# A change to a kernel

A Trainium2 kernel in raw Bass. Each change is traced through the code before it is run; then its result is given, and at the end why.

## The inputs

From the reference program:

~~~python
kernel_name = 'mk_prb_d1_jaxref_r8_83dc16'
~~~

The reference program's inputs, by name, type and shape:

~~~text
L0_attn_hidden_states: float32 [4, 1024, 256]
L0_attn_w_q: float32 [256, 256]
L0_attn_w_k: float32 [256, 256]
L0_attn_w_v: float32 [256, 256]
L0_attn_w_o: float32 [256, 256]
L0_attn_eg_w1: float32 [64, 256]
L0_attn_eg_b1: float32 [64]
L0_attn_eg_w2: float32 [1, 64]
L0_attn_eg_b2: float32 [1]
L0_attn_memory_gate: float32 [16]
L0_attn_fine_memories: float32 [4, 16, 16, 16]
L0_attn_fine_memory_norms: float32 [4, 16, 16]
L0_ffn_gate_weight: float32 [8, 256]
L0_ffn_w_gate: float32 [8, 176, 256]
L0_ffn_w_up: float32 [8, 176, 256]
L0_ffn_w_down: float32 [8, 256, 176]
L0_ffn_sw_gate: float32 [352, 256]
L0_ffn_sw_up: float32 [352, 256]
L0_ffn_sw_down: float32 [256, 352]
~~~

## The kernel

This version passes the check below. Parts that the changes do not touch are left out, as marked.

~~~python
import numpy as np
import concourse.bass as bass
from concourse import mybir
from collections import Counter
from contextlib import ExitStack
F32 = mybir.dt.float32
F32R = mybir.dt.float32r
BF16 = mybir.dt.bfloat16
I32 = mybir.dt.int32
ALU = mybir.AluOpType
ACT = mybir.ActivationFunctionType
AX = mybir.AxisListType
P = 128
B, SEQ, H = 4, 1024, 256
T = B * SEQ
NTA = T // P
NT = SEQ // P
NS = 2
ST = SEQ // NS
TS = ST // P
KC = H // P
NH, HD, NM = 16, 16, 4
HH = NH // KC
HE = HD + 1
VC = 32
E, F, FS = 8, 176, 352
TOP = 2
FC = F // 2
# ... lines 29 to 31 left out
NP = NH // 2
PP = NP // KC
MV = NM * (HD + 1) + HE
# ... lines 35 to 42 stand in the diff
NBLK = TOP * T // P + E - 1
UNROLL = 4
SLOTS = -(-(NBLK + 1) // UNROLL) * UNROLL
NI = SLOTS + 8
WUP = KC * E * 2 * F
WQKV = KC * 3 * H
W_PIECE, Q_PIECE = WUP // B, WQKV // B
D_PIECE = E * 2 * H // B
def places(nc, scope):
    def sb(name, shape, dt=F32):
        return scope.enter_context(nc.sbuf_tensor(name, shape, dt))
    def bank(name):
        return scope.enter_context(nc.psum_tensor(name, [P, 512], F32))
    def sem(name):
        return scope.enter_context(nc.semaphore(name))
# ... lines 58 to 62 left out
def chain(eng, done, before=0):
    links = [0]
    def link(ins):
        links[0] += 1
        ins.then_inc(done, 1)
        eng.wait_ge(done, before + links[0])
    return link, links
TOKEN_LINKS = 15
REGION = T + P
SCATTERED = 16 * TOP * NT
def tokens_phase(nc, d, c, w):
    with ExitStack() as scope:
        sb, bank, sem = places(nc, scope)
        by_tile = "p (t n) -> p t n"
        sq_old, sk_old = (c[n][:, :, :].rearrange("p k n -> p (k n)") for n in ("sqT", "skT"))
# ... lines 78 to 91 stand in the diff
            return [shared_w[:, at + i * size:at + (i + 1) * size]
                    .rearrange("p (k n) -> p k n", k=k) for i in range(2)]
# ... lines 94 to 108 left out
        mask = sb("mask", [P, NT + 1, E], BF16)
# ... lines 110 to 135 left out
        s_const, s_sw, s_swh, s_swl, s_pro = (
# ... lines 137 to 142 left out
        s_st, s_mv, s_rstd, s_xn = sem("t_st"), sem("t_mv"), sem("t_rstd"), sem("t_xn")
# ... lines 144 to 147 left out
        s_lgT, s_lg, s_mask, s_pre, s_pos, s_slot = (
# ... lines 149 to 151 left out
        s_wh, s_wl, s_dve, s_pool = sem("t_wh"), sem("t_wl"), sem("t_dve"), sem("t_pool")
# ... lines 153 to 180 left out
        def _(sp):
# ... lines 182 to 184 left out
            def tails():
                sp.wait_ge(s_tail, 1)
                sp.wait_ge(c["s_load"], (c["n_load"] - 1) * 16)
                for e in range(E):
                    at = sp.value_load(tail_i[0:1, e:e + 1], min_val=0, max_val=E * REGION - P)
# ... lines 190 to 234 left out
        def _(pe):
            pe.wait_ge(s_ident, 16)
            for it in range(B // 2):
                for u in range(2):
# ... lines 239 to 252 left out
                    def hidden(k):
# ... lines 254 to 357 left out
        def _(act):
# ... lines 359 to 361 left out
            def shared_high(n):
                st, parts = shared[n]
# ... lines 364 to 375 left out
            for it in range(B // 2):
                for u in range(2):
# ... lines 378 to 396 left out
                    def high(k):
# ... lines 398 to 445 left out
            for i, (what, j) in enumerate(EARLY):
                ps = (ps_g + ps_u)[i]
# ... lines 448 to 458 left out
        def _(dve):
# ... lines 460 to 465 left out
            def norm_stats(b, u, loaded):
# ... lines 467 to 469 left out
                for t in range(NT):
                    if b == 2 and t % TS == 0:
                        dve.wait_ge(s_first[t // TS], 16)
                    ins = dve.bn_stats(stats[:, t, :], x_in[u][:, t, :])
                ins.then_inc(s_st, 1)
                dve.wait_ge(s_st, b + 1)
# ... lines 476 to 480 left out
            def shared_low(n):
                st, parts = shared[n]
                dve.wait_ge(s_swh, n + 1)
                dve.tensor_tensor(parts[1], st, parts[0].bitcast(F32), ALU.subtract).then_inc(s_swl, 1)
            shared_low(0)
            shared_low(1)
# ... lines 487 to 492 stand in the diff
            table, tables = chain(dve, s_tab)
            def block_tables():
# ... lines 495 to 508 left out
                table(dve.tensor_scalar(blk[:, :], c["blk_row"][:, :], last1[:, 0:1], None, ALU.min))
# ... lines 510 to 532 left out
            def early_sums():
                for i, (what, j) in enumerate(EARLY):
                    to = c[{"q": "sqT", "k": "skT"}[what]][:, j, 0:ST]
# ... lines 536 to 546 left out
            for it in range(B // 2):
                for u in range(2):
# ... lines 549 to 587 left out
                        dve.tensor_scalar(c["alive"][:, :], c["nsum"][:, :], EPS, None, ALU.is_ge)
# ... lines 589 to 637 left out
                    for n, (part, st, size) in enumerate(pieces):
                        at = bass.ds((b - 2) * size, size)
# ... lines 640 to 659 left out
        def _(pool):
# ... lines 661 to 665 left out
            def scale_and_shift(b):
# ... lines 667 to 671 left out
                pool.tensor_tensor(shift[:, :], shift[:, :], rstd[:, :], ALU.mult).then_inc(s_rstd, 1)
            scale_and_shift(2)
            pool.wait_ge(c["s_load"], (c["n_load"] - 1) * 16)
            for it in range(B // 2):
                for u in range(2):
# ... lines 677 to 684 left out
                    for t in range(NT):
                        for k in range(TOP):
                            pool.indirect_dma_start(
                                d["rows"], bass.IndirectOffsetOnAxis(ap=slot_i[u][:, k, t:t + 1], axis=0),
                                xn[u][:, t, :], None).then_inc(s_sc[u], 16)
# ... lines 690 to 696 stand in the diff
        xg = [sb(f"xg{i}", [P, H]) for i in range(UNROLL)]
        xb = [[sb(f"xb{q}{i}", [P, KC, P], F32R) for i in range(2)] for q in range(2)]
        silu = [sb(f"silu2{q}", [P, F]) for q in range(2)]
# ... lines 700 to 708 left out
        s_ga = [sem(f"e_ga{i}") for i in range(UNROLL)]
# ... lines 710 to 712 left out
        s_dn, s_y, s_yst = sem("e_dn"), sem("e_y"), [sem(f"e_yst{q}") for q in range(2)]
# ... lines 714 to 725 stand in the diff
        def _(sp):
            def fetch(j, buf):
                at = sp.value_load(c["start"][0:1, j], min_val=0, max_val=E * REGION - P)
                sp.dma_start(xg[buf][:, :], d["rows"][bass.ds(at, P), :]).then_inc(s_ga[buf], 16)
# ... lines 730 to 752 left out
        def _(pe):
# ... lines 754 to 770 left out
            with pe.Fori(0, SLOTS // UNROLL) as it:
# ... lines 772 to 775 left out
                at = [columns(-2), columns(-1), columns(0)]
# ... lines 777 to 801 left out
        def _(act):
            def high_tokens(q):
                act.activation(xb[q][0][:, :, :], ps_x[q][:, 0:H].rearrange("p (k n) -> p k n", k=KC),
                               ACT.Copy).then_inc(s_xh, 1)
# ... lines 806 to 809 left out
            def blocks(it):
                for u in range(UNROLL):
                    n = it * UNROLL + (u + 4)
                    q, o = u % 2, (u - 1) % 2
                    act.wait_ge(s_up, n + 1)
                    act.activation(silu[q][:, :], ps_up[q][:, 0:F], ACT.Silu).then_inc(s_silu, 1)
                    act.wait_ge(s_xT, n + 3)
                    high_tokens(q)
                    act.wait_ge(s_hT, n)
# ... lines 819 to 833 stand in the diff
            link, _ = chain(dve, s_tab)
# ... lines 835 to 837 left out
                ins = (dve.tensor_scalar(hb[0][i][:, :, :], c["ident"][0:FC, :].unsqueeze(1).broadcast_to([FC, 2, P]),
                                       0.0, None, ALU.mult))
            ins.then_inc(s_init, 1)
            for j in range(2):
                dve.wait_ge(s_xh, 5 + j)
                dve.tensor_tensor(xb[j][1][:, :, :], ps_x[j][:, 0:H].rearrange("p (k n) -> p k n", k=KC),
                                  xb[j][0][:, :, :].bitcast(F32), ALU.subtract).then_inc(s_xl, 1)
# ... lines 845 to 848 left out
            with dve.Fori(0, SLOTS // UNROLL) as it:
                for u in range(UNROLL):
# ... lines 851 to 854 left out
                    dve.tensor_tensor(h_sb[q][:, :], ps_up[q][:, F:2 * F], silu[q][:, :],
                                      ALU.mult).then_inc(s_h, 1)
                    dve.wait_ge(s_xh, n + 3)
                    dve.tensor_tensor(xb[q][1][:, :, :], ps_x[q][:, 0:H].rearrange("p (k n) -> p k n", k=KC),
                                      xb[q][0][:, :, :].bitcast(F32), ALU.subtract).then_inc(s_xl, 1)
                    result(n, q, it * 32 + 16 + (16 if u >= 2 else 0))
                    dve.wait_ge(s_hh, n)
                    dve.tensor_tensor(hb[o][1][:, :, :], ps_h[o][0:FC, 0:2 * P].rearrange("p (k n) -> p k n", k=2),
                                      hb[o][0][:, :, :].bitcast(F32), ALU.subtract).then_inc(s_hl, 1)
            result(SLOTS + 4, 0, SLOTS * 8 + 16)
            dve.wait_ge(s_tables, 1)
            dve.tensor_copy(c["from"][:, :, :], c["slots"][:, :, :])
# ... lines 867 to 870 left out
        def _(pool):
            for signal, count in start_at:
                pool.sem_inc(signal, count)
# ... lines 874 to 881 stand in the diff
            sums_, tiny = (w_all[:, 4 * NTA * E + i * NTA:4 * NTA * E + (i + 1) * NTA] for i in range(2))
            per_slot = c["run"][:, :].unsqueeze(1).unsqueeze(1).broadcast_to([P, TOP, NTA, E])
# ... lines 884 to 899 left out
            link(pool.tensor_tensor(sums_, sums_, tiny, ALU.mult))
# ... lines 901 to 977 stand in the diff
            order.append(("mean", b, 0, 0))
        order += [("keys", b, t, 0), more[0], ("hidden", b, t, 0)]
# ... lines 980 to 982 left out
            order += [("norms", *tiles[i + 1], j) for j in range(NB3)]
# ... lines 984 to 994 left out
        if i:
            order.append(("outT", *tiles[i - 1], 0))
    order += [("fine", B, NT - 1, 0), ("fine", B, NT - 1, 1), ("oproj", B, NT - 2, 0), ("outT", B, NT - 1, 0),
              ("oproj", B, NT - 1, 0)]
    return [x for x in order if x]
# ... lines 1000 to 1006 stand in the diff
    with ExitStack() as scope:
        sb, bank_, sem = places(nc, scope)
# ... lines 1009 to 1024 stand in the diff
        elu_e = sb("elu_e", [P, 2, ST])
        qsum, qtot, qmean = c["qsum"], sb("qtot", [P, KC]), sb("qmean", [P, KC, P])
        mw, mw_m = sb("mw", [P, NP, NM, 2]), sb("mw_m", [P, 2, NP, 2])
        probs = sb("probs", [P, 4, 4, P])
        k_tok = sb("k_tok", [P, H])
        state = sb("state", [P, KC, HH * HE])
        den = sb("den", [P, NH])
        rn_of = [sb(f"rn{q}", [P, NP, NM + 1, 2]) for q in range(2)]
        local, coarseT = c["mem_rows"][:, NM * H:(NM + 1) * H], sb("coarseT", [P, KC, P])
# ... lines 1034 to 1036 left out
        rest = sb("rest", [P, H])
# ... lines 1038 to 1041 left out
        yg = [sb(f"yg{i}", [P, TOP, H]) for i in range(GATHERS)]
        tick_a = sb("tick_a", [P, 1])
# ... lines 1044 to 1050 stand in the diff
        s_x = c["s_x"]
        s_bx, s_out = ([sem(f"a_{n}{s}") for s in range(NS)] for n in ("bx", "out"))
        s_yc, s_ysum, s_sum = sem("a_yc"), sem("a_ysum"), sem("a_sum")
        ready = {name: sem(f"a_ps_{name}") for name in
                 ("xT", "q", "v", "mean", "k", "norms", "keys", "scores", "outT", "coarseT",
                  "hidden", "values", "local", "gate", "state", "oproj")}
# ... lines 1057 to 1065 stand in the diff
        s_coarse, s_coarseT, s_hid, s_e, s_prod = (
            sem("a_coarse"), sem("a_coarseT"), sem("a_hid"), sem("a_e"), sem("a_prod"))
        s_rest, s_att, s_attT = sem("a_rest"), sem("a_att"), sem("a_attT")
        a_batch = [
            (s_x, 16), (s_tick, NT), (s_qtot, 1), (s_yc, NT),
            (s_ysum, NT), (s_sum, NT), (s_xh, NS * KC), (s_xl, NS * KC), (s_v, NT),
            (s_elu, 2 * NS * KC), (s_sq, NS * KC), (s_sk, NS * KC), (s_qmean, 1), (s_mean, 1), (s_mx, 1),
# ... lines 1073 to 1081 stand in the diff
            "state": NT - 1, "oproj": NT}
# ... lines 1083 to 1090 stand in the diff
        def since(eng, signal, count):
            if count > given[signal.name]:
                eng.wait_ge(signal, count - given[signal.name])
# ... lines 1094 to 1108 left out
        def use_bank(pe, item):
            n = TURN[item]
            if n >= NR:
                name, b, m, j = RING[n - NR]
                since(pe, last_reader[name], read_count(b, name, m, j))
            return ring[n % NR]
# ... lines 1115 to 1119 left out
        def _(sp):
# ... lines 1121 to 1123 left out
            def half(s):
                return slice(s * TS, (s + 1) * TS)
            def load_base(b, s):
                since(sp, s_out[s], 16 * (b - 1))
                sp.dma_start(total[:, half(s), :], base_src[b - 1, :, half(s), :]).then_inc(s_bx[s], 16)
# ... lines 1129 to 1163 stand in the diff
                since(sp, s_out[s], 16 * B)
        @block.tensor
        def _(pe):
# ... lines 1167 to 1179 stand in the diff
                        since(pe, s_x, bb * 16 + 16)
                        for i in range(TS):
                            mm = pe.transpose(ps[:, i * P:(i + 1) * P],
                                              x_in[:, n * TS + i, j * P:(j + 1) * P], c["ident"][:, :])
                    elif what in ("q", "k"):
                        since(pe, s_xl, bb * NS * KC + (n + 1) * KC)
                        for kc in range(KC):
                            at = kc * 3 * H + (what == "k") * H + j * P
# ... lines 1188 to 1190 left out
                    elif what == "v":
                        since(pe, s_xl, bb * NS * KC + (t // TS + 1) * KC)
                        for kc in range(KC):
                            at = kc * 3 * H + 2 * H
                            mm = three(pe, ps[:, 0:H], [xT[i][:, kc, (t % TS) * P:(t % TS + 1) * P] for i in range(2)],
                                       [w["wqkv"][i][:, at:at + H] for i in range(2)], kc == 0, kc == KC - 1)
                    elif what == "mean":
                        since(pe, s_qmean, b + 1)
                        for m in range(KC):
# ... lines 1200 to 1226 stand in the diff
                        since(pe, s_att, b * NT + t + 1)
                        for m in range(KC):
                            mm = pe.transpose(ps[:, m * P:(m + 1) * P], att[:, m * P:(m + 1) * P], c["ident"][:, :])
# ... lines 1230 to 1244 left out
                    elif what == "values":
                        since(pe, s_v, b * NT + t + 1)
# ... lines 1247 to 1253 stand in the diff
                        if t:
                            since(pe, s_state, b * (NT - 1) + t)
                            for m in range(KC):
                                pe.matmul(ps[:, m * HH * HE:(m + 1) * HH * HE], sqT[:, m, tok], state[:, m, :],
# ... lines 1258 to 1266 stand in the diff
                        mm = pe.matmul(ps[:, 0:1], hid[:, :], c["w2"][:, :], start=True, stop=True)
                    elif what == "state":
# ... lines 1269 to 1274 left out
                                           skip_group_check=True)
                    mm.then_inc(ready[what], 1)
# ... lines 1277 to 1295 stand in the diff
                        continue
                    if what == "mexp":
# ... lines 1298 to 1300 left out
                    ps = bank(item)
                    since(act, ready[what], bb * stage_times[what] + nth(what, n, j))
                    if what == "xT":
                        since(act, ready["v"], bb * NT + n * TS)
                        act.activation(xT[0][:, j, :], ps[:, :], ACT.Copy).then_inc(s_xh, 1)
# ... lines 1306 to 1310 left out
                                       ACT.Relu).then_inc(s_elu, 1)
                    elif what == "v":
# ... lines 1313 to 1322 stand in the diff
                        act.activation(k_tok[:, :], ps[:, 0:H], ACT.Copy).then_inc(s_ktok, 1)
                    elif what == "outT":
                        since(act, ready["oproj"], b * NT + t - 1)
                        act.activation(attT[t % 2][:, :, :], ps[:, 0:H].rearrange("p (k n) -> p k n", k=KC),
                                       ACT.Copy).then_inc(s_attT, 1)
                        tile = (b - 1) * NT + t
                        rows = yg[tile % GATHERS]
                        act.wait_ge(s_ga[tile % GATHERS], 16 * TOP * (tile // GATHERS + 1))
                        for k in range(TOP):
                            ins = act.activation(rows[:, k, :], rows[:, k, :], ACT.Copy,
                                                 scale=c["cw"][:, k, tile:tile + 1])
                        ins.then_inc(s_yc, 1)
                    elif what == "coarseT":
                        since(act, ready["hidden"], b * NT + t)
                        act.activation(coarseT[:, :, :], ps[:, 0:H].rearrange("p (k n) -> p k n", k=KC),
                                       ACT.Copy).then_inc(s_coarseT, 1)
                    elif what == "hidden":
                        since(act, ready["gate"], b * NT + t)
                        act.activation(hid[:, :], ps[0:G1, 0:P], ACT.Relu, bias=c["b1"][:, 0:1]).then_inc(s_hid, 1)
# ... lines 1342 to 1345 left out
                    elif what == "gate":
                        since(act, s_rest, b * NT + t)
                        act.activation(e_t[:, 0:1], ps[:, 0:1], ACT.Tanh,
                                       bias=half_b2[:, 0:1], scale=0.5).then_inc(s_e, 1)
            walk(ATT_ORDER)
        @block.vector
        def _(dve):
# ... lines 1353 to 1365 left out
            def walk(items):
                link, _ = chain(dve, s_dve)
# ... lines 1368 to 1382 stand in the diff
                    if what == "xT":
                        since(dve, s_xh, bb * NS * KC + n * KC + j + 1)
                        dve.tensor_tensor(xT[1][:, j, :], ps[:, :], xT[0][:, j, :].bitcast(F32),
                                          ALU.subtract).then_inc(s_xl, 1)
                    elif what in ("q", "k"):
# ... lines 1388 to 1390 left out
                        if what == "q":
                            dve.scalar_tensor_tensor(sqT[:, j, sup], elu_e[:, i % 2, :], 1.0, sqT[:, j, sup],
                                                     ALU.min, ALU.add, accum_out=qsum[:, j, n:n + 1]
                                                     ).then_inc(s_sq, 1)
                            since(dve, s_sq, bb * NS * KC + n * KC + j + 1)
                        else:
                            dve.scalar_tensor_tensor(skT[:, j, sup], elu_e[:, i % 2, :], 1.0, skT[:, j, sup],
                                                     ALU.min, ALU.add).then_inc(s_sk, 1)
# ... lines 1399 to 1429 left out
                    elif what == "norms":
# ... lines 1431 to 1433 left out
                        both = with_mem[t % 2]
# ... lines 1435 to 1480 left out
                    elif what == "fine":
                        if j == 0:
                            since(dve, s_att, b * NT + t)
                        half = slice(j * PP, (j + 1) * PP)
# ... lines 1485 to 1494 left out
        def _(pool):
            def walk(items):
                link, _ = chain(pool, s_pool)
# ... lines 1498 to 1504 left out
                            bass.IndirectOffsetOnAxis(ap=c["from"][:, k, tile:tile + 1], axis=0)
# ... lines 1506 to 1508 left out
                for what, b, t, j in items:
                    if what == "outT":
# ... lines 1511 to 1513 left out
                        rows = yg[tile % GATHERS]
# ... lines 1515 to 1520 left out
                    elif what == "fine" and j == KC - 1:
# ... lines 1522 to 1527 left out
                        pool.tensor_tensor(att[:, :], att[:, :], rest[:, :], ALU.add).then_inc(s_att, 1)
            walk(ATT_ORDER)
def build(nc, d):
    d["rows"] = nc.dram_tensor("d_rows", (E * REGION, H), F32, kind="Internal").ap()
# ... lines 1532 to 1541 stand in the diff
                loads.append((t[:, :, :], d[name].rearrange("(k p) n -> p k n", p=P)))
            else:
                loads.append((t[:, :], d[name]))
        c["loads"], c["n_load"], c["s_load"] = loads, len(loads), sem("c_load")
        c["from"], c["cw"] = sb("from_row", [P, TOP, NTA], I32), sb("cw", [P, TOP, NTA])
# ... lines 1547 to 1554 stand in the diff
        w = {"wqkv": [sb(f"wqkv{i}", [P, WQKV], F32R) for i in range(2)]}
        with ExitStack() as experts:
            sb, _, _ = places(nc, experts)
            c["chosen"] = sb("chosen", [P, (TOP + 1) * NTA * E])
# ... lines 1559 to 1614 left out
    for name, rows in (("xn", T), ("base", T), ("grouped_y", (SLOTS + 1) * P)):
# ... lines 1616 to 1620 left out
~~~

## The check

Each version is built for the chip and then run in the instruction-level simulator with its race detector on. The run must end, and the outputs must be finite and agree with the reference within bounds. A version can fail by a data race, a semaphore race, a deadlock, NaN or inf, wrong values, a read of memory that it has not written, or a refusal by the build. The simulator fills memory that was never written with NaN and refuses most reads of bytes that still belong to an earlier tile.

## Change 1, to the kernel above

~~~diff
--- before.py
+++ after.py
@@ -35,8 +35,7 @@
 CF = NM * 2 * HD
 CC = CF + 2 * HD
 WN = CC + 2 * (NM + 1)
-BP = 512 // WN
-NB3 = -(-NP // BP)
+NB3 = PP
 SF = (P, P, FS - 2 * P)
 STEPS = ((0, 2), (1, 2), (0, 0), (0, 1), (1, 0), (1, 1))
 HSLOT = {(s, f): 3 if (s, f) == (1, 2) else f for s, f in STEPS}
@@ -78,14 +77,11 @@
         v_old = c["v1"][:, :, :, :].rearrange("p t h e -> p (t h e)")
         x_in = [x.rearrange(by_tile, t=NT) for x in (sk_old, v_old[:, 0:NT * H])]
         xn = [x.rearrange(by_tile, t=NT) for x in (sq_old, v_old[:, NT * H:])]
-        hT_size = (len(SF) + 1) * ST
-        q_old, k_old = (c[n][:, :, :].rearrange("p g n -> p (g n)") for n in ("q_half", "k_half"))
-        xT = [q_old[:, i * KC * SEQ:(i + 1) * KC * SEQ].rearrange("p (k n) -> p k n", k=KC) for i in range(2)]
-        hT = [k_old[:, i * hT_size:(i + 1) * hT_size].rearrange("p (f n) -> p f n", f=len(SF) + 1)
-              for i in range(2)]
-        silu, hf = (x[:, :, :] for x in c["parts"]["q"])
-        stage_d = c["parts"]["k"][0][0:FC, :, :].rearrange("p k n -> p (k n)")
-        stage_w, stage_q = c["mem_rows"][:, :], sb("stage_q", [P, Q_PIECE])
+        xT = [sb(f"xT{i}", [P, KC, SEQ], F32R) for i in range(2)]
+        hT = [sb(f"hT{i}", [P, len(SF) + 1, ST], F32R) for i in range(2)]
+        silu, hf = sb("silu", [P, KC, ST]), sb("hf", [P, KC, ST])
+        stage_d = sb("stage_d", [FC, D_PIECE])
+        stage_w, stage_q = c["mem_rows"][:, :], c["memory_or_stage"]
         n_sg, n_su, n_sd = KC * (FS + E), KC * FS, len(SF) * H
         shared_w = sb("shared_w", [P, 2 * (n_sg + n_su + n_sd)], F32R)
         def of_shared(at, size, k):
@@ -487,6 +483,8 @@
             def constants():
                 dve.wait_ge(c["s_load"], (c["n_load"] - 1) * 16)
                 dve.tensor_scalar(c["region"][:, :], c["region"][:, :], float(REGION) / T, None, ALU.mult)
+                dve.tensor_reduce(c["parity"][:, :], c["same_head"][:, :].rearrange("p (g r) -> p r g", r=2),
+                                  AX.X, ALU.add)
                 dve.tensor_copy(before_bf[:, :], c["before"][:, :]).then_inc(s_pro, 1)
                 dve.wait_ge(s_pro, 1)
                 dve.memset(c["before"][:, :], 1.0).then_inc(s_ones, 1)
@@ -690,7 +688,6 @@
                             if b < B and k:
                                 pool.wait_ge(s_sc[u], it * SCATTERED + 16 * TOP * (t + 1))
 TABLE_LINKS = 0
-MEMORY_AT = 10
 def experts_phase(nc, d, c, w):
     with ExitStack() as scope:
         sb, bank, sem = places(nc, scope)
@@ -714,12 +711,8 @@
         start_at = [(s_xT, 4), (s_xh, 4), (s_xl, 4), (s_up, 4), (s_silu, 4), (s_h, 4),
                     (s_hT, 3), (s_hh, 3), (s_hl, 3), (s_dn, 2), (s_y, 2)]
         grouped_y = d["grouped_y"].rearrange("(i p) c -> i p c", p=P)
-        mem = c["chosen"][:, 0:NP * MV].rearrange("p (g n) -> p g n", g=NP)
-        mem_high, mem_row = (x[:, :, :].rearrange("p k n -> p (k n)")[:, 0:NP * MV]
-                             .rearrange("p (g n) -> p g n", g=NP) for x in c["parts"]["q"])
-        lows = {"q": c["parts"]["q"][1][:, :, :], "k": sb("k_low", [P, KC, ST])[:, :, :]}
-        s_mem, s_tables, s_mdone, s_mhigh, s_high, s_pool, s_stack, s_zero = (
-            sem(f"e_{n}") for n in ("mem", "tables", "mdone", "mhigh", "high", "pool", "stack", "zero"))
+        raw = sb("raw", [P, KC, MV])
+        s_mem, s_tables, s_pool = (sem(f"e_{n}") for n in ("mem", "tables", "pool"))
         total_w = c["mem_rows"][:, NP * WN:NP * WN + NTA]
         block = scope.enter_context(nc.Block(no_gpsimd_drain=True))
         @block.sync
@@ -819,15 +812,7 @@
                     act.wait_ge(s_dn, n - 2)
                     act.activation(hb[o][0][:, :, :], ps_h[o][0:FC, 0:2 * P].rearrange("p (k n) -> p k n", k=2),
                                    ACT.Copy).then_inc(s_hh, 1)
-            blocks(0)
-            for what in ("q", "k"):
-                act.activation(c["parts"][what][0][:, :, :].bitcast(F32R),
-                               c[{"q": "sqT", "k": "skT"}[what]][:, :, 0:ST], ACT.Copy).then_inc(s_high, 1)
-            with act.Fori(1, MEMORY_AT) as it:
-                blocks(it)
-            act.wait_ge(s_mdone, 1)
-            act.activation(mem_high.bitcast(F32R), mem[:, :, :], ACT.Copy).then_inc(s_mhigh, 1)
-            with act.Fori(MEMORY_AT, SLOTS // UNROLL) as it:
+            with act.Fori(0, SLOTS // UNROLL) as it:
                 blocks(it)
         @block.vector
         def _(dve):
@@ -874,8 +859,6 @@
             for signal in s_yst:
                 pool.sem_inc(signal, 16)
             link, _ = chain(pool, s_pool)
-            halves = {"q": c["q_half"][:, :, :].bitcast(F32), "k": c["k_half"][:, :, :].bitcast(F32)}
-            sums = {"q": c["sqT"], "k": c["skT"]}
             w_all = c["mem_rows"]
             ex = w_all[:, 0:NTA * E].rearrange("p (t e) -> p t e", e=E)
             each = w_all[:, NTA * E:(TOP + 1) * NTA * E].rearrange("p (k t e) -> p k t e", k=TOP, e=E)
@@ -901,77 +884,59 @@
             link(pool.tensor_tensor(total_w, c["cw"][:, 0, :], c["cw"][:, 1, :], ALU.add))
             link(pool.tensor_tensor(total_w, total_w, sums_, ALU.add))
             pool.sem_inc(s_tables, 1)
-            for to, name in ((mem[:, :, 0:NM * HD], "mem"), (mem[:, :, NM * HD:NM * (HD + 1)], "mem_norms")):
-                pool.dma_start(to, d[name].rearrange("p (g n) -> p g n", g=NP)).then_inc(s_mem, 16)
-            link(pool.memset(lows["k"][0:16, 0, :], 0.0))
-            for r in range(2):
-                pool.dma_start(halves["q"][64 * r + 3 * HD:64 * (r + 1), :, :],
-                               lows["k"][0:16, 0, :].unsqueeze(1).broadcast_to([16, NP, ST])).then_inc(s_zero, 16)
-            pool.wait_ge(s_zero, 32)
-            for n, what in enumerate(("q", "k")):
-                pool.wait_ge(s_high, n + 1)
-                both = [c["parts"][what][0][:, :, :], lows[what]]
-                link(pool.tensor_tensor(both[1], sums[what][:, :, 0:ST], both[0], ALU.subtract))
-                for g in range(PP):
-                    for r in range(2):
-                        for slot, i in enumerate((0, 1, 0) if what == "q" else (0, 0, 1)):
-                            pool.dma_start(halves[what][64 * r + HD * slot:64 * r + HD * (slot + 1), g:NP:PP, :],
-                                           both[i][(2 * g + r) * HD:(2 * g + r + 1) * HD, :, :]
-                                           ).then_inc(s_stack, 16)
-            pool.wait_ge(s_stack, 16 * 3 * 2 * NP)
+            for q in range(PP):
+                for r in range(2):
+                    rows = slice((2 * q + r) * HD, (2 * q + r + 1) * HD)
+                    for at, n, name in ((0, NM * HD, "mem"), (NM * HD, NM, "mem_norms")):
+                        source = d[name].rearrange("p (g n) -> p g n", g=NP)[64 * r:64 * r + HD, q:NP:PP, :]
+                        pool.dma_start(raw[rows, :, at:at + n], source).then_inc(s_mem, 16)
             for t in range(NT):
                 link(pool.memset(c["v1"][:, t, :, HD:VC], 0.0))
             link(pool.memset(c["v1"][:, :, :, HD:HE], 1.0))
-            fine, norms_ = mem[:, :, 0:NM * HD], mem[:, :, NM * HD:NM * (HD + 1)]
-            coarse_m, coarse_n = mem[:, :, NM * (HD + 1):MV - 1], mem[:, :, MV - 1:MV]
-            pool.wait_ge(s_mem, 32)
+            fine, norms_ = raw[:, :, 0:NM * HD], raw[:, :, NM * HD:NM * (HD + 1)]
+            coarse_m, coarse_n = raw[:, :, NM * (HD + 1):MV - 1], raw[:, :, MV - 1:MV]
+            pool.wait_ge(s_mem, 16 * 2 * 2 * PP)
             link(pool.tensor_tensor(coarse_m, fine[:, :, 0:HD], fine[:, :, HD:2 * HD], ALU.add))
             link(pool.tensor_tensor(coarse_n, norms_[:, :, 0:1], norms_[:, :, 1:2], ALU.add))
             for i in range(2, NM):
                 link(pool.tensor_tensor(coarse_m, coarse_m, fine[:, :, i * HD:(i + 1) * HD], ALU.add))
                 link(pool.tensor_tensor(coarse_n, coarse_n, norms_[:, :, i:i + 1], ALU.add))
-            pool.tensor_tensor(coarse_m, coarse_m, c["alive"][:, NM:NM + 1].unsqueeze(2).broadcast_to([P, NP, HD]),
-                               ALU.mult).then_inc(s_mdone, 1)
-            pool.wait_ge(s_mhigh, 1)
-            link(pool.tensor_tensor(mem[:, :, :], mem[:, :, :], mem_high, ALU.subtract))
-            mem_rows = c["mem_rows"][:, 0:NP * WN].rearrange("p (g w) -> p g w", g=NP)
-            of_fine = mem_rows[:, :, 0:CF].rearrange("p g (n r e) -> p g n r e", r=2, e=HD)
-            of_norms = mem_rows[:, :, CC:WN].rearrange("p g (n r) -> p g n r", r=2)
+            link(pool.tensor_tensor(coarse_m, coarse_m, c["alive"][:, NM:NM + 1].unsqueeze(2).broadcast_to([P, KC, HD]),
+                                    ALU.mult))
+            memory = c["memory"]
+            of_fine = memory[:, :, 0:CF].rearrange("p k (n r e) -> p k n r e", r=2, e=HD)
+            of_norms = memory[:, :, CC:WN].rearrange("p k (n r) -> p k n r", r=2)
             for r in range(2):
                 to = [(of_fine[:, :, n, r, :], slice(n * HD, (n + 1) * HD)) for n in range(NM)]
-                to += [(mem_rows[:, :, CF + r * HD:CF + (r + 1) * HD], slice(NM * (HD + 1), MV - 1)),
+                to += [(memory[:, :, CF + r * HD:CF + (r + 1) * HD], slice(NM * (HD + 1), MV - 1)),
                        (of_norms[:, :, 0:NM, r], slice(NM * HD, NM * (HD + 1))),
                        (of_norms[:, :, NM:NM + 1, r], slice(MV - 1, MV))]
                 for out, z in to:
-                    link(pool.tensor_tensor(out, mem_high[:, :, z],
-                                            c["hi_of"][:, r:r + 1].unsqueeze(2).broadcast_to([P, NP, z.stop - z.start]),
+                    link(pool.tensor_tensor(out, raw[:, :, z],
+                                            c["parity"][:, r:r + 1].unsqueeze(2).broadcast_to([P, KC, z.stop - z.start]),
                                             ALU.mult))
-                link(pool.tensor_tensor(mem_row, mem[:, :, :],
-                                        c["lo_of"][:, r:r + 1].unsqueeze(2).broadcast_to([P, NP, MV]), ALU.mult))
-                for out, z in to:
-                    link(pool.tensor_tensor(out, out, mem_row[:, :, z], ALU.add))
 def attention_order():
-    order = [("xT", 1, 1, 0), ("xT", 1, 1, 1)] + [("norms", 1, 0, j) for j in range(NB3)]
+    order = [("mask", 1, 0, 0), ("mask", 1, 0, 1), ("xT", 1, 1, 0), ("xT", 1, 1, 1)] + [("norms", 1, 0, j) for j in range(NB3)]
     tiles = [(b, t) for b in range(1, B + 1) for t in range(NT)]
     for i, (b, t) in enumerate(tiles):
-        fill = {0: [("k", b, 1, 0), ("split", b, 1, 0), None, ("k", b, 1, 1), ("split", b, 1, 1)],
+        fill = {0: [("k", b, 1, 0), ("k", b, 1, 1), None, ("mask", b, 1, 0), ("mask", b, 1, 1)],
                 1: [None, None, ("v", b, 4, 0)],
                 2: [None, ("v", b, 5, 0), ("v", b, 6, 0)],
                 3: [None, None, ("v", b, 7, 0)]}.get(t, [])
         if b < B:
             a = b + 1
             fill = {3: [None, None, ("v", b, 7, 0), ("xT", a, 0, 0), ("xT", a, 0, 1)],
-                    4: [("q", a, 0, 0), ("q", a, 0, 1), ("split", a, 0, 0), ("k", a, 0, 0), None],
-                    5: [("k", a, 0, 1), ("split", a, 0, 1), ("v", a, 0, 0)],
+                    4: [("q", a, 0, 0), ("q", a, 0, 1), ("k", a, 0, 0)],
+                    5: [("k", a, 0, 1), None, ("v", a, 0, 0), ("mask", a, 0, 0), ("mask", a, 0, 1)],
                     6: [("v", a, 1, 0), ("v", a, 2, 0), ("v", a, 3, 0)],
                     7: [("xT", a, 1, 0), ("xT", a, 1, 1), None, ("q", a, 1, 0), ("q", a, 1, 1)]}.get(t, fill)
         more = fill + [None] * 5
-        order += [("scores", b, t, 0), ("scores", b, t, 1)]
+        order += [("scores", b, t, j) for j in range(2)]
+        if i:
+            order.append(("fine", *tiles[i - 1], 0))
+        order += [("scores", b, t, j) for j in range(2, 4)] + [("coarseT", b, t, 0)]
         if not i:
             order += [("q", 1, 1, 0), ("q", 1, 1, 1)]
-        if i:
-            order.append(("fine", *tiles[i - 1], 0))
-        order += [("coarseT", b, t, 0), ("scores", b, t, 2), ("scores", b, t, 3)]
         if i:
             order.append(("fine", *tiles[i - 1], 1))
         if t == 0:
@@ -1000,7 +965,7 @@
 ATT_ORDER = attention_order()
 NR = 7
 GATHERS = 3
-NO_BANK = ("weights", "mexp", "split", "fine", "rest", "fold", "state")
+NO_BANK = ("weights", "mexp", "mask", "fine", "rest", "fold", "state")
 RING = [x for x in ATT_ORDER if x[0] not in NO_BANK]
 TURN = {use: n for n, use in enumerate(RING)}
 def attention_phase(nc, d, c, w):
@@ -1009,16 +974,12 @@
         x_in = c["x_in"]
         xT = [sb(f"a_xT{i}", [P, KC, ST], F32R) for i in range(2)]
         sqT, skT, v1, alive = (c[n] for n in ("sqT", "skT", "v1", "alive"))
-        mem_st = sb("mem_st", [P, NP, WN], F32R)
-        parts = {"q": c["parts"]["q"], "k": c["parts"]["k"] + [sb("k_part1", [P, KC, ST])]}
+        masked = [sb(f"masked{r}", [P, KC, SEQ]) for r in range(2)]
         pick = c["ident"][:, :].rearrange("p (i n) -> p i n", n=VC)[:, :, 0:HE]
         keep, gate = c["keep"], sb("gate_s", [P, NH])
         half_b2 = sb("half_b2", [P, 1])
         over_keep, half_gate = sb("over_keep", [P, NH]), sb("half_gate", [P, NH])
         ones = c["before"]
-        st = {what: [c[f"{what}_half"][:, :, :], sb(f"{what}_st1", [P, NP, ST], F32R)[:, :, :]]
-              for what in ("q", "k")}
-        part_of = {what: [x[:, :, :].bitcast(F32R) for x in parts[what]] for what in ("q", "k")}
         valT = sb("valT", [P, 4, P])
         with_mem = [sb(f"with_mem{q}", [P, NP, WN]) for q in range(2)]
         norm_bd = sb("norm_bd", [P, KC, PP, NM, 2])
@@ -1044,7 +1005,7 @@
         total = sb("total", [P, NT, H])
         ring = [bank_(f"a_ring{i}") for i in range(NR)]
         sums = bank_("a_sums")
-        s_pro, s_pdve = sem("a_pro"), sem("a_pdve")
+        s_pdve = sem("a_pdve")
         s_dve, s_pool = sem("a_dve"), sem("a_pool")
         s_tick, s_qtot = sem("a_tick"), sem("a_qtot")
         s_ga = [sem(f"a_ga{i}") for i in range(GATHERS)]
@@ -1057,9 +1018,8 @@
         s_valT = sem("a_valT")
         s_xh, s_xl, s_v = sem("a_xh"), sem("a_xl"), sem("a_v")
         s_elu, s_elu_used, s_sq, s_sk = sem("a_elu"), sem("a_elu_used"), sem("a_sq"), sem("a_sk")
-        s_ph, s_pl, s_st = ({what: sem(f"a_{n}_{what}") for what in ("q", "k")} for n in ("ph", "pl", "st"))
+        s_mask = sem("a_mask")
         s_with = sem("a_with")
-        s_zero = sem("a_zero")
         s_qmean, s_mean, s_mx, s_mexp = sem("a_qmean"), sem("a_mean"), sem("a_mx"), sem("a_mexp")
         s_ktok, s_probs, s_state, s_local = (
             sem("a_ktok"), sem("a_probs"), sem("a_state"), sem("a_local"))
@@ -1073,9 +1033,7 @@
             (s_mexp, 1), (s_with, NB3 * NT), (s_ktok, NT), (s_probs, 4 * NT), (s_state, NT - 1),
             (s_local, NT), (s_coarse, NT), (s_coarseT, NT), (s_hid, NT), (s_e, NT), (s_prod, KC * NT),
             (s_rest, NT), (s_att, NT), (s_attT, NT), (s_valT, NT)]
-        STACKED = 16 * 3 * NP
-        a_batch += [(s_ph[what], NS) for what in "qk"] + [(s_pl[what], NS) for what in "qk"]
-        a_batch += [(s_st[what], NS * STACKED) for what in "qk"]
+        a_batch += [(s_mask, NS * 2)]
         stage_times = {
             "xT": NS * KC, "q": NS * KC, "v": NT, "mean": 1, "k": NS * KC, "norms": NB3 * NT, "keys": NT,
             "scores": 4 * NT, "outT": NT, "coarseT": NT, "hidden": NT, "values": NT, "local": NT, "gate": NT,
@@ -1083,8 +1041,6 @@
         a_batch += [(ready[name], n) for name, n in stage_times.items()] + [(s_elu_used, 2 * NS * KC)]
         first_half = [(s_xh, KC), (s_xl, KC), (s_v, TS), (s_elu, 2 * KC), (s_elu_used, 2 * KC), (s_sq, KC), (s_sk, KC)]
         first_half += [(ready[n], KC) for n in ("xT", "q", "k")] + [(ready["v"], TS)]
-        first_half += [(signal[what], 1) for signal in (s_ph, s_pl) for what in "qk"]
-        first_half += [(s_st[what], STACKED) for what in "qk"]
         given = Counter()
         for signal, count in a_batch + first_half:
             given[signal.name] += count
@@ -1129,35 +1085,16 @@
             def store(b, s):
                 since(sp, s_sum, b * NT + (s + 1) * TS)
                 sp.dma_start(out_v[b - 1, s, :, :, :], total[:, half(s), :]).then_inc(s_out[s], 16)
-            def stack(what, b, s):
-                since(sp, s_pl[what], b * NS + s + 1)
-                since(sp, ready["scores"], (b - 1) * 4 * NT + (s + 1) * 4 * TS)
-                for g in range(PP):
-                    for r in range(2):
-                        for slot, i in enumerate((0, 1, 0) if what == "q" else (0, 0, 1)):
-                            sp.dma_start(st[what][s][64 * r + HD * slot:64 * r + HD * (slot + 1), g:NP:PP, :]
-                                         .bitcast(F32),
-                                         parts[what][i][(2 * g + r) * HD:(2 * g + r + 1) * HD, :, :]
-                                         ).then_inc(s_st[what], 16)
             load_base(1, 0)
-            for r in range(2):
-                of = slice(64 * r + 3 * HD, 64 * (r + 1))
-                sp.dma_start(st["q"][1][of, :, :].bitcast(F32), st["q"][0][of, :, :].bitcast(F32)
-                             ).then_inc(s_zero, 16)
             for b in range(1, B + 1):
                 if b < B:
                     since(sp, ready["xT"], b * NS * KC + NS * KC)
                     fetch(b + 1)
-                stack("q", b, 1)
                 if b > 1:
                     store(b - 1, 1)
-                stack("k", b, 1)
                 load_base(b, 1)
-                if b < B:
-                    stack("q", b + 1, 0)
                 store(b, 0)
                 if b < B:
-                    stack("k", b + 1, 0)
                     load_base(b + 1, 0)
             store(B, 1)
             for s in range(NS):
@@ -1167,13 +1104,11 @@
             def walk(items):
                 for item in items:
                     what, b, n, j = item
-                    if item == ("norms", 1, 0, 0):
-                        since(pe, s_pro, 1)
                     if what in NO_BANK and what != "state":
                         continue
                     bb, t = b, n
-                    tok, col = slice(t * P, (t + 1) * P), slice(t % TS * P, (t % TS + 1) * P)
-                    if what == "scores" and j % 2:
+                    tok = slice(t * P, (t + 1) * P)
+                    if what in ("scores", "norms") and j:
                         continue
                     ps = use_bank(pe, item) if what != "state" else sums
                     if what == "xT":
@@ -1200,27 +1135,30 @@
                             mm = pe.matmul(ps[:, m * NM * HH:(m + 1) * NM * HH], qmean[:, m, :],
                                            norm_bd[:, m, :, :, :], start=True, stop=True)
                     elif what == "norms":
-                        since(pe, s_st["q"], b * NS * STACKED + (t // TS + 1) * STACKED)
-                        if b == 1 and t == TS:
-                            pe.wait_ge(s_zero, 32)
-                        for i, g in enumerate(range(j * BP, min((j + 1) * BP, NP))):
-                            mm = pe.matmul(ps[:, i * WN:(i + 1) * WN], st["q"][t // TS][:, g, col],
-                                           mem_st[:, g, :],
-                                           start=True, stop=True)
+                        since(pe, s_sq, b * NS * KC + (t // TS + 1) * KC)
+                        to = [ps] + [use_bank(pe, (what, b, n, i)) for i in range(1, NB3)]
+                        for m in range(KC):
+                            for q in range(PP):
+                                rows = slice(32 * q, 32 * (q + 1))
+                                mm = pe.matmul(to[q][:, m * WN:(m + 1) * WN], sqT[rows, m, tok],
+                                               c["memory"][rows, m, :], start=True, stop=True)
+                                if m == KC - 1:
+                                    mm.then_inc(ready["norms"], 1)
+                        continue
                     elif what == "keys":
                         since(pe, s_sk, b * NS * KC + (t // TS + 1) * KC)
                         for m in range(KC):
                             mm = pe.transpose(ps[:, m * P:(m + 1) * P], skT[:, m, tok], c["ident"][:, :])
                     elif what == "scores":
-                        since(pe, s_st["k"], b * NS * STACKED + (t // TS + 1) * STACKED)
-                        two = [ps, use_bank(pe, (what, b, n, j + 1))]
-                        for i in range(PP):
-                            g = (j // 2) * PP + i
-                            for r in range(2):
-                                rows = slice(64 * r, 64 * r + 3 * HD)
-                                mm = pe.matmul(two[r][:, i * P:(i + 1) * P], st["k"][t // TS][rows, g, col],
-                                               st["q"][t // TS][rows, g, col], start=True, stop=True)
-                                if i == PP - 1:
+                        since(pe, s_mask, b * NS * 2 + (t // TS + 1) * 2)
+                        since(pe, s_sq, b * NS * KC + (t // TS + 1) * KC)
+                        to = [ps] + [use_bank(pe, (what, b, n, i)) for i in range(1, PP)]
+                        for i in range(4):
+                            for q in range(PP):
+                                rows, m, r = slice(32 * q, 32 * (q + 1)), i // 2, i % 2
+                                mm = pe.matmul(to[q][:, i * P:(i + 1) * P], masked[r][rows, m, tok], sqT[rows, m, tok],
+                                               start=True, stop=True)
+                                if i == 3:
                                     mm.then_inc(ready["scores"], 1)
                         continue
                     elif what == "outT":
@@ -1247,7 +1185,7 @@
                         for g in range(4):
                             since(pe, s_probs, b * NT * 4 + t * 4 + g + 1)
                             for i in range(4):
-                                h = 2 * ((g // 2) * PP + i) + g % 2
+                                h = 2 * ((i // 2) * PP + g) + i % 2
                                 mm = pe.matmul(ps[VC * i:VC * (i + 1), g * P:(g + 1) * P], v1[:, t, h, :],
                                                probs[:, g, i, :], start=True, stop=True)
                     elif what == "local":
@@ -1258,9 +1196,8 @@
                                           start=(m == 0), stop=False)
                         since(pe, s_valT, b * NT + t + 1)
                         for g in range(4):
-                            at = (g // 2) * 2 * PP + g % 2
-                            mm = pe.matmul(ps[:, 0:NH * HE].rearrange("p (h e) -> p h e", e=HE)
-                                           [:, at:at + 2 * PP - 1:2, :], valT[:, g, :], pick,
+                            mm = pe.matmul(ps[:, 0:NH * HE].rearrange("p (m g n) -> p m g n", m=KC, g=PP)[:, :, g, :],
+                                           valT[:, g, :], pick.rearrange("p (m r) e -> p m r e", m=KC),
                                            start=(t == 0 and g == 0), stop=(g == 3))
                     elif what == "gate":
                         since(pe, s_hid, b * NT + t + 1)
@@ -1277,19 +1214,16 @@
             walk(ATT_ORDER)
         @block.scalar
         def _(act):
-            act.activation(mem_st[:, :, :], c["mem_rows"][:, 0:NP * WN].rearrange("p (g w) -> p g w", g=NP),
-                           ACT.Copy).then_inc(s_pro, 1)
             def walk(items):
                 for item in items:
                     what, b, n, j = item
                     bb, t = b, n
-                    if what == "split":
-                        name = "qk"[j]
-                        since(act, {"q": s_sq, "k": s_sk}[name], bb * NS * KC + (n + 1) * KC)
-                        since(act, s_st[name], (bb * NS + n) * STACKED)
-                        act.activation(part_of[name][0],
-                                       {"q": sqT, "k": skT}[name][:, :, n * ST:(n + 1) * ST],
-                                       ACT.Copy).then_inc(s_ph[name], 1)
+                    if what == "mask":
+                        since(act, s_sk, b * NS * KC + (n + 1) * KC)
+                        since(act, ready["scores"], (b - 1) * 4 * NT + (n + 1) * 4 * TS)
+                        half = slice(n * ST, (n + 1) * ST)
+                        act.activation(masked[j][:, :, half], skT[:, :, half], ACT.Copy,
+                                       scale=c["parity"][:, j:j + 1]).then_inc(s_mask, 1)
                         continue
                     if what not in ("xT", "q", "k", "v", "keys", "outT", "coarseT", "hidden", "values", "gate",
                                     "mexp", "norms"):
@@ -1313,10 +1247,9 @@
                         act.activation(v1[:, t, :, 0:HD], ps[:, 0:H].rearrange("p (h e) -> p h e", e=HD),
                                        ACT.Copy).then_inc(s_v, 1)
                     elif what == "norms":
-                        g = min(BP, NP - j * BP)
                         since(act, s_prod, b * KC * NT + KC * (t - 1))
-                        act.activation(with_mem[t % 2][:, j * BP:j * BP + g, :],
-                                       ps[:, 0:g * WN].rearrange("p (g w) -> p g w", g=g),
+                        act.activation(with_mem[t % 2][:, j:NP:PP, :],
+                                       ps[:, 0:KC * WN].rearrange("p (m w) -> p m w", m=KC),
                                        ACT.Copy).then_inc(s_with, 1)
                     elif what == "keys":
                         since(act, ready["state"], b * (NT - 1) + t)
@@ -1368,15 +1301,7 @@
                 for item in items:
                     what, b, n, j = item
                     bb, t = b, n
-                    if what in ("mexp", "v", "coarseT", "keys", "hidden", "outT", "values", "gate"):
-                        continue
-                    if what == "split":
-                        name = "qk"[j]
-                        since(dve, s_ph[name], bb * NS + n + 1)
-                        dve.tensor_tensor(part_of[name][1],
-                                          {"q": sqT, "k": skT}[name][:, :, n * ST:(n + 1) * ST],
-                                          parts[name][0][:, :, :], ALU.subtract
-                                          ).then_inc(s_pl[name], 1)
+                    if what in ("mexp", "v", "coarseT", "keys", "hidden", "outT", "values", "gate", "mask"):
                         continue
                     ps = bank(item)
                     rn, coarse = rn_of[t % 2], coarse_of[t % 2]
@@ -1532,10 +1457,9 @@
     with ExitStack() as scope:
         sb, _, sem = places(nc, scope)
         c = {name: sb(name, list(shape)) for name, shape in (
-            ("ident", (P, P)), ("before", (P, P)), ("causal", (P, P)), ("same_head", (P, HH)), ("hi_of", (P, 2)), ("lo_of", (P, 2)), ("rank_e", (P, E)), ("region", (P, E)), ("blk_row", (P, NI)),
+            ("ident", (P, P)), ("before", (P, P)), ("causal", (P, P)), ("same_head", (P, HH)), ("rank_e", (P, E)), ("region", (P, E)), ("blk_row", (P, NI)),
             ("lane", (P, 1)), ("wo", (P, KC, H)), ("w1", (P, KC, G1)), ("b1", (G1, 1)), ("w2", (G1, 1)),
             ("b2", (P, 1)), ("gate", (P, NH)), ("norms", (P, KC, NM)))}
-        c["number"] = sb("number", [P, NTA], I32)
         loads = []
         for name, t in c.items():
             if len(t.shape) == 3:
@@ -1547,8 +1471,8 @@
         c["x_in"], c["s_x"] = sb("xn_in", [P, NT, H]), sem("a_x")
         c["sqT"], c["skT"] = sb("sqT", [P, KC, SEQ]), sb("skT", [P, KC, SEQ])
         c["v1"] = sb("v1", [P, NT, NH, VC])
-        c["q_half"], c["k_half"] = sb("q_st0", [P, NP, ST], F32R), sb("k_st0", [P, NP, ST], F32R)
-        c["parts"] = {what: [sb(f"{what}_part{i}", [P, KC, ST]) for i in range(n)] for what, n in (("q", 2), ("k", 1))}
+        c["parity"], c["memory_or_stage"] = sb("parity", [P, 2]), sb("memory_or_stage", [P, Q_PIECE])
+        c["memory"] = c["memory_or_stage"][:, 0:KC * WN].rearrange("p (k w) -> p k w", k=KC)
         c["mem_rows"], c["qsum"] = sb("mem_rows", [P, W_PIECE]), sb("qsum", [P, KC, NS])
         c["alive"], c["nsum"] = sb("alive", [P, NM + 1]), sb("nsum", [P, NM + 1])
         c["keep"] = sb("keep", [P, NH])
~~~

### Trace

1. The diff, in order.
- `BP` goes and `NB3 = PP`.
- Tokens phase: `xT`, `hT`, `silu`, `hf`, `stage_d` become own tensors; `stage_q` becomes `c["memory_or_stage"]`.
- DVE `constants` adds a reduce into `c["parity"]`.
- Experts: `raw` replaces `mem`, `mem_high`, `mem_row`, `lows`; six semaphores go; the ACT loop becomes one `Fori`; Pool builds `c["memory"]`.
- Order: `mask` replaces `split`; all four `scores` precede `coarseT`.
- Attention: `masked` replaces `st` and `parts`; `s_mask` is new; SP `stack` and the `s_zero` copies go.
- PE `norms`, `scores`, `values` and `local` are re-indexed; ACT masks and unpacks norms; DVE skips `mask`.
- Top level: `hi_of`, `lo_of`, `number`, `q_half`, `k_half` and `parts` go; `parity` and `memory_or_stage` come.

2. Constants. NP=8, PP=4, KC=2, CF=128, CC=160, WN=170, MV=85. Old NB3 was ceil(8/3)=3; it is now 4. One bank holds KC*WN=340 fp32, below 512. `memory` takes 340 of Q_PIECE=384 elements.

3. Space in the tokens phase. Removed persistent bytes: 2*16384+3*4096=45056, plus 128 for `number` and 16 for the two small tables. Added: `xT` 16384, `hT` 2*4*512*4=16384, `silu` and `hf` 8192, `stage_d` 4096, which is 45056. `memory_or_stage` replaces `stage_q` at 1536 each, and `parity` adds 8. The sum does not grow. In attention, 16384 for `masked` replaces two 16384-byte stacks and more.

4. `parity`. `same_head` [128,8] viewed as [128,2,4] and summed over the last axis gives [128,2], matching the output. With 16 rows per head, column r is 1 where (p//16)%2==r. DVE has waited on `(c["n_load"] - 1) * 16` first; the readers are Pool and ACT in later blocks. Does dropping `number` leave a reader behind? None is printed, and the load loop sizes `n_load` itself.

5. `raw` on Pool. The loops issue 4*2*2=16 DMAs of 16 counts, 256; the wait is `16 * 2 * 2 * PP` = 256, so every DMA must be complete. For q=1, r=1, rows 48..63 receive source rows 64..79, groups 1 and 5, shape [16,2,64]. Columns 0..67 come from DMA; 68..83 and 84 are written by the first adds before they are read. All 128 rows are covered.

6. `memory`. Columns 0..127 come from (n,r,e), 128..159 from the coarse part for r=0,1, and 160..169 from (n,r) with n=0..4. Nothing remains NaN. Each product is linked. The same bytes held `stage_q` in the tokens block, which closed before; `total_w` sits in `mem_rows`, elsewhere.

7. ACT in experts. `with act.Fori(0, SLOTS // UNROLL)` starts with n=4, the value `blocks(0)` used, and runs to n=75 at it=17, u=3. The removed `s_high` and `s_mhigh` had waits only in the removed Pool code, and DVE's `s_tables` wait keeps its `sem_inc`.

8. Mask counts. `given[s_mask]`=4, with no first-half credit. For b=1, t=0, PE waits 4+2-4=2, met by the two initial masks. For t=4 it waits 4, met by mask (1,1) in tile 0. For b=2, t=0: 8+2-4=6, met in tile 5 of batch 1. For b=4, t=7: 16+4-4=16, equal to all 16 masks.

9. Mask hazards. It reads `skT` after `s_sk`: b=1, n=0 needs 6, given is 4+2=6, made in the early phase. Before overwriting `masked` half 0 for b=2, ACT waits scores 32+16-32=16, all of tiles 0..3. For half 1 it waits 32, all of batch 1. Mask (2,0) stands in tile 5, after those scores. Fill lists still have at most five entries.

10. `sqT` has new PE readers, `norms` and `scores`. Arrival: `s_sq` for t=4 waits 8-6=2, and q(1,1) is in tile 0. Can q(2,0) overwrite half 0 too early? ACT's overwrite is among left-out lines. The printed `local` already reads `sqT[:, m, tok]` on PE, and the scores of that tile come before it; matmuls start and complete in program order, as the Trainium skill's TensorE page states, so a guard for `local` covers the new readers. For `skT` the new reader is on ACT, where the old `split` also read it.

11. Row tiles. The q loop runs matmuls on rows 32q..32q+31, four row tiles. Do two share a bank? The Trainium skill's PSUM page makes that a collision. `to[q]` is a separate ring turn for each q; the four uses are consecutive in `RING` because `fine` is in `NO_BANK`, and 4 is below NR=7, so the banks differ. Start partitions 0, 32, 64, 96 are legal.

12. Does claiming four banks at once deadlock? For scores j=0 at turn n, the fourth needs the reader of turn n-4, an item ahead of the scores in every walk. At the start, turns are xT 0..1, norms 2..5, scores 6..9; turn 9 waits for the reader of turn 2, norms j=0, whose ACT work depends on no later PE item. This closes.

13. Layout. Scores bank q, slot i has m=i//2, r=i%2, and `masked[r]` leaves head 8m+2q+r. `values` uses 2*((i//2)*4+g)+i%2, the same. `local` writes offset 136m+34g+17r, equal to 17h; the moving operand [P,2,2,17] gives 68 values in (m,r,e) order, against an output [P,2,34]. The kept `mean` matmul likewise pairs a flat output with a many-dimensional operand. Norms bank j fills groups j and j+4, matching m*4+q.

14. Increments. Norms give four `ready` per tile, at m==1; `stage_times` and `s_with` both use NB3*NT=32. Scores give four, at i==3. The DVE norms wait is left out; nothing printed fixes it at three.

15. SP. Without `stack`, its waits are xT, `s_sum` and `s_out`. Fetch(3) waits for xT(2,1), in tile 7 of batch 1, which needs fetch(2) and other SP loads that are issued earlier. No cycle appears.

16. Weighing. No fault was found. The riskiest access is PE reading `sqT` directly against the next batch's overwrite; `local`'s later read on the same in-order engine closes it as far as printed lines go. Left-out uses of NB3 carry the remaining risk. The forecast is a pass.

Verdict before the run: it passes the check (chance of passing: 80 in 100).

### Result

The version passed the check. It also gave the right result on a Trainium2 chip.

## Why change 1 passed

A near version failed with a data race:

~~~text
PsumBankConflict: PSUM bank conflict (core 0): PE WRITE(a_ring2) and the earlier PE WRITE(a_ring2) both use PSUM bank 2, partitions 0-31, and nothing orders them: the earlier instruction is PE instruction #1937 and engine PE is only synchronized with PE instructions through #1928. PSUM collision: two Tensor Engine matmuls from different row tiles (stationary operands at SBUF partitions 0 and 32, tiling mode 32x128) write the same PSUM bank quadrant (partitions 0-127 and 0-127) without ordering. The PE array runs different row tiles of one tiling mode concurrently; on trn2 this is NRT error 1004 (PSUM_COLLISION) at 4 or more fp32 columns per matmul and silently wrong sums at 1-2 columns.
[cut]
~~~

From that version to this one (the hunks that bear on the fault; one other is left out):

~~~diff
--- before.py
+++ after.py
@@ -36,6 +36,5 @@
 CC = CF + 2 * HD
 WN = CC + 2 * (NM + 1)
-BP = 512 // WN
-NB3 = -(-NP // BP)
+NB3 = PP
 SF = (P, P, FS - 2 * P)
 STEPS = ((0, 2), (1, 2), (0, 0), (0, 1), (1, 0), (1, 1))
@@ -966,6 +965,4 @@
 ATT_ORDER = attention_order()
 NR = 7
-PAIRS = (0, 3, 6, 1, 4, 7, 2, 5)
-LAST_PAIRS = (2, 5, 7)
 GATHERS = 3
 NO_BANK = ("weights", "mexp", "mask", "fine", "rest", "fold", "state")
@@ -1141,10 +1138,11 @@
                         since(pe, s_sq, b * NS * KC + (t // TS + 1) * KC)
                         to = [ps] + [use_bank(pe, (what, b, n, i)) for i in range(1, NB3)]
-                        for pair in PAIRS:
-                            m, rows, i = pair // PP, slice(32 * (pair % PP), 32 * (pair % PP + 1)), pair % BP
-                            mm = pe.matmul(to[pair // BP][:, i * WN:(i + 1) * WN], sqT[rows, m, tok],
-                                           c["memory"][rows, m, :], start=True, stop=True)
-                            if pair in LAST_PAIRS:
-                                mm.then_inc(ready["norms"], 1)
+                        for m in range(KC):
+                            for q in range(PP):
+                                rows = slice(32 * q, 32 * (q + 1))
+                                mm = pe.matmul(to[q][:, m * WN:(m + 1) * WN], sqT[rows, m, tok],
+                                               c["memory"][rows, m, :], start=True, stop=True)
+                                if m == KC - 1:
+                                    mm.then_inc(ready["norms"], 1)
                         continue
                     elif what == "keys":
~~~

The easiest place to break was the `norms` product. It contracts over `rows = slice(32 * q, 32 * (q + 1))`, so its eight matmuls use four row tiles. The rule comes from the message and from the Trainium skill's PSUM page: different row tiles of one tiling mode may not write one bank quadrant unordered, even on the one Tensor Engine. Here `to[q][:, m * WN:(m + 1) * WN]` sends row tile q only to bank q. The two writes of a bank, m=0 and m=1, share a row tile. `NB3 = PP` claims four ring turns, and 2*170=340 columns fit in one bank of 512.

The near version packed by `pair // BP` with BP=3, while the row tile was `pair % PP`. Its first bank took pairs 0, 1, 2 (row tiles 0, 1, 2), its second took 3, 4, 5 (3, 0, 1), and its third took 6, 7 (2, 3). `PAIRS` spread a bank's writes apart but put no wait between them. The message names `a_ring2` and operands at partitions 0 and 32. That is likely pairs 0 and 1, since the first `norms` claim is turn 2, though it does not name the pairs. `scores` keeps the same rule through `to[q]`.

The trace in hindsight. The forecast was right. Step 11 decided it: it asks whether two row tiles share a bank and closes that with a separate ring turn for each q. One count is false: step 1 says that six semaphores go from the experts phase, but the diff removes five (`mdone`, `mhigh`, `high`, `stack`, `zero`). The forecast does not rest on that count. Step 16 ranks the `sqT` overwrite as the riskiest access, whereas the near run failed at the place step 11 covers. Step 10 rests on a left-out overwrite and on `local` already being a reader; step 14 leaves the DVE `norms` wait open. The pass shows neither fault in the simulator, and the chip run gave the right result; the text of those hidden lines stays unseen.

To carry over. When matmuls are changed to contract over 32-row slices, list the row tile and PSUM bank of each one and check that no bank quadrant receives two row tiles of one tiling mode without a wait or an explicit drain between them; spacing them in issue order is not a wait.
